# A change to a kernel

A Trainium2 kernel in Tile. Each change is traced through the code before it is run; then its result is given, and at the end why.

## The inputs

From the reference program:

~~~python
kernel_name = 'mk_gnn_ffn_d2_gnn_r16_6a7632'
~~~

The reference program's inputs, by name, type and shape:

~~~text
x: float32 [3125, 256]
src: int32 [50000]
dst: int32 [50000]
L0_gnn_W: float32 [256, 512]
L0_gnn_b: float32 [256]
L0_ffn_Wg: float32 [8, 256]
L0_ffn_bg: float32 [8]
L0_ffn_W1: float32 [8, 1024, 256]
L0_ffn_b1: float32 [8, 1024]
L0_ffn_W2: float32 [8, 256, 1024]
L0_ffn_b2: float32 [8, 256]
L1_gnn_W1: float32 [256, 256]
L1_gnn_W2: float32 [256, 256]
L1_gnn_b: float32 [256]
L1_ffn_router_w: float32 [8, 256]
L1_ffn_w1: float32 [8, 256, 256]
L1_ffn_b1: float32 [8, 256]
L1_ffn_w2: float32 [8, 256, 256]
L1_ffn_b2: float32 [8, 256]
~~~

## The kernel

This version passes the check below. Parts that the changes do not touch are left out, as marked.

~~~python
from contextlib import ExitStack
import concourse.bass as bass
import concourse.tile as tile
from concourse import mybir
from concourse.masks import make_identity
from concourse._compat import with_exitstack
F32 = mybir.dt.float32
F16 = mybir.dt.float16
BF16 = mybir.dt.bfloat16
I32 = mybir.dt.int32
AF = mybir.ActivationFunctionType
OP = mybir.AluOpType
AX = mybir.AxisListType
P = 128
D = 256
N = 3125
T = (N + P - 1) // P
LAST = N - (T - 1) * P
E = 50000
# ... lines 20 to 26 stand in the diff
GC = 20
NK = (E + T * (P - 1)) // P
KC = 416
NE = 8
H = 1024
HC = H // P
KD = D // P
EPS = 1e-5
assert NK <= KC
HALVES = ((0, 14), (14, T))
UNITS = (4, 3)
FIXED = [NE * u for u in UNITS]
SX = 2
XS = 10
def tokens(h):
    t0, t1 = HALVES[h]
    return min(t1 * P, N) - t0 * P
def extra(h):
    each = tokens(h) - UNITS[h] * P
    return max(min(-(-each // (SX * P)) * m, (2 * tokens(h) - m * (UNITS[h] * P - SX * P + 1)) // (SX * P))
               for m in range(1, NE + 1))
assert max(extra(h) for h in range(2)) <= XS
W = 4
GT = P // W
GW = (T * GT + P - 1) // P
SG = GT // 2
B = 32
NB = (E - P) // B + 2
BL = (E + B - 1) // B
def groups(n, size, first=0):
    return [(a, min(a + size, n)) for a in range(first, n, size)]
def run(steps):
    while True:
        try:
            next(steps)
        except StopIteration as end:
            return end.value
def pairs(ap, n):
    return ap[:, :, None, :].to_broadcast([P, ap.shape[1], n // 2, 2])
def in_pairs(ap):
    return ap.rearrange("p m (n i) -> p m n i", i=2)
def broadcast_rows(ap, n):
    return bass.AP(tensor=ap.tensor, offset=ap.offset, ap=[[0, P], [1, n]])
@with_exitstack
def gnn_ffn_kernel(ctx: ExitStack, tc: tile.TileContext, x, src_a, src_d, dst_d, dst_row,
                   gW, gb, fWg, fbg, fW1, fb1, fW2, fb2,
                   hW1, hW2, hb, rW, mw1, mb1, mw2, mb2, out):
    nc = tc.nc
    PSUM = bass.MemoryType.PSUM
    const = ctx.enter_context(tc.tile_pool(name="const", bufs=1))
    keep = ctx.enter_context(tc.tile_pool(name="keep", bufs=1))
    small = ctx.enter_context(tc.tile_pool(name="small", bufs=2))
    psum = ctx.enter_context(tc.tile_pool(name="psum", bufs=2, space=PSUM))
    dram = ctx.enter_context(tc.tile_pool(name="dram", bufs=1, space=bass.MemoryType.DRAM))
    def bank(shape, dtype, tag, bufs=2):
        return psum.tile(shape, dtype, tag=tag, name=tag, bufs=bufs)
    ENGINES = {mybir.EngineType.PE, mybir.EngineType.DVE, mybir.EngineType.Activation,
               mybir.EngineType.Pool, mybir.EngineType.SP}
    in_order = ExitStack()
    in_order.enter_context(tc.manual_schedule(engines=ENGINES))
    X = keep.tile([P, T, D], F32)
    si_all = keep.tile([P, CD], I32)
    nc.sync.dma_start(out=si_all, in_=src_d)
    for a, b in groups(T - 1, 6):
        nc.sync.dma_start(out=X[:, a:b, :], in_=x[a * P:b * P, :].rearrange("(t p) d -> p t d", p=P))
    di_all = keep.tile([P, CD], I32)
    nc.sync.dma_start(out=di_all, in_=dst_d)
    iota_i = const.tile([P, KC], I32)
    nc.gpsimd.iota(iota_i, pattern=[[1, KC]], base=0, channel_multiplier=0)
    ident = const.tile([P, P], F32)
# ... lines 97 to 104 stand in the diff
    nc.gpsimd.iota(rowi, pattern=[[1, 2]], base=0, channel_multiplier=2)
    upwardi = const.tile([P, NE], I32)
    nc.gpsimd.iota(upwardi, pattern=[[-1, NE]], base=NE, channel_multiplier=0)
    before_f = const.tile([P, NE, NE], F32)
    nc.gpsimd.memset(before_f, 1.0)
    nc.gpsimd.affine_select(out=before_f, in_=before_f, compare_op=OP.is_gt, fill=0.0, base=0,
                            pattern=[[1, NE], [-1, NE]], channel_multiplier=0)
    upper = const.tile([P, P], F32)
    nc.gpsimd.memset(upper, 1.0)
    nc.gpsimd.affine_select(out=upper, in_=upper, compare_op=OP.is_gt, fill=0.0, base=0,
                            pattern=[[1, P]], channel_multiplier=-1)
    eps = const.tile([P, 1], F32)
    nc.vector.memset(eps, EPS)
    zero_b = const.tile([P, 2 * D], BF16)
    nc.vector.memset(zero_b, 0.0)
    zeros = zero_b.bitcast(F32)
    nc.vector.memset(X[:, T - 1, :], 0.0)
    nc.sync.dma_start(out=X[:LAST, T - 1, :], in_=x[(T - 1) * P:, :])
    nf = (BL + P - 1) // P
    fi = keep.tile([P, nf], I32)
    nc.vector.memset(fi, 1 << 20)
    iota_f = const.tile([P, KC], F32)
    iota_h = const.tile([P, KC], F16)
    iota_b = const.tile([P, P], BF16)
    before = const.tile([P, NE, NE], BF16)
    upper_b = const.tile([P, P], BF16)
    tile1 = const.tile([P, T, 2], BF16)
    ones_f = const.tile([P, P], F32)
    ones_b = const.tile([P, 1], BF16)
    all_b = const.tile([P, P], BF16)
    row2 = const.tile([P, 2], F32)
    upward = const.tile([P, NE], F32)
    real = const.tile([P, 1], F32)
    node = const.tile([P, T], F32)
    def constants():
        nc.vector.tensor_copy(iota_f, iota_i)
        nc.vector.tensor_copy(iota_h, iota_i)
        nc.vector.tensor_copy(iota_b, iota_i[:, :P])
        nc.vector.tensor_copy(before, before_f)
        nc.vector.tensor_copy(upper_b, upper)
        nc.vector.tensor_copy(tile1, iota_i[:, 1:T + 1, None].to_broadcast([P, T, 2]))
        nc.vector.memset(ones_f, 1.0)
        nc.vector.memset(ones_b, 1.0)
        nc.vector.memset(all_b, 1.0)
        nc.vector.tensor_copy(row2, rowi)
        nc.vector.tensor_copy(upward, upwardi)
        nc.vector.tensor_scalar(real, row2[:, 0:1], float(2 * LAST), None, OP.is_lt)
        nc.vector.tensor_copy(node, nodei)
    of_first = ExitStack()
    fconst = of_first.enter_context(tc.tile_pool(name="fconst", bufs=1, side="right", reuse_waits="tile"))
    gWo = fconst.tile([P, KD, D + 2 * NE], F32)
    nc.scalar.dma_start(out=gWo[:, :, :D], in_=gW[:D, :].rearrange("(k p) o -> p k o", p=P))
    gWn = fconst.tile([P, KD, D + NE], F32)
    nc.scalar.dma_start(out=gWn[:, :, :D], in_=gW[D:, :].rearrange("(k p) o -> p k o", p=P))
    gbc = fconst.tile([P, KD], F32)
    nc.scalar.dma_start(out=gbc, in_=bass.AP(tensor=gb.tensor, offset=gb.offset, ap=[[1, P], [P, KD]]))
    gbt = fconst.tile([P, D], F32)
    nc.scalar.dma_start(out=gbt, in_=broadcast_rows(gb, D))
    fWgt = const.tile([P, KD, NE], F32)
    nc.scalar.dma_start(out=fWgt, in_=fWg.rearrange("(k p) e -> p k e", p=P))
    fbgt = const.tile([P, NE], F32)
    nc.scalar.dma_start(out=fbgt, in_=broadcast_rows(fbg, NE))
    nc.scalar.dma_start(out=fi[:, :nf - 1], in_=bass.AP(tensor=dst_row.tensor, offset=dst_row.offset,
                                                        ap=[[B, P], [B * P, nf - 1]]))
    nc.scalar.dma_start(out=fi[:BL - (nf - 1) * P, nf - 1:],
                        in_=bass.AP(tensor=dst_row.tensor, offset=dst_row.offset + (nf - 1) * B * P,
                                    ap=[[B, BL - (nf - 1) * P], [1, 1]]))
    hW1t = const.tile([P, KD, D], F32)
    nc.scalar.dma_start(out=hW1t, in_=hW1.rearrange("(k p) o -> p k o", p=P))
    hW2t = const.tile([P, KD, D], F32)
    nc.scalar.dma_start(out=hW2t, in_=hW2.rearrange("(k p) o -> p k o", p=P))
    hbt = const.tile([P, D], F32)
    nc.scalar.dma_start(out=hbt, in_=broadcast_rows(hb, D))
    rWt = const.tile([P, KD, NE], F32)
    nc.scalar.dma_start(out=rWt, in_=rW.rearrange("(k p) e -> p k e", p=P))
    wtab = dram.tile([NB, 2, P], I32, name="wtab")
    deg = keep.tile([P, T], F32)
    has = keep.tile([P, T], F32)
    nbr = keep.tile([P, T], I32)
    chunk = keep.tile([P, T], I32)
# ... lines 185 to 199 left out
    ztab = dram.tile([T * P, D + NE], F32, name="ztab")
    mvx = fconst.tile([P, T, 2], F32)
    dev = fconst.tile([P, T], F32)
    gates = fconst.tile([P, 2, NE], F32)
    extra = fconst.tile([P, T, 2 * NE], F32)
    pre = fconst.tile([P, T, NE], F32)
    minus = fconst.tile([P, T], F32)
    hT = fconst.tile([P, T, KD, P], F32)
    def stat(src, mv, t):
        st = small.tile([P, 6], F32, tag="st", name="st", bufs=4)
        nc.vector.bn_stats(st, src)
        nc.vector.bn_aggr(mv[:, t, :], st)
    def root(mv, t0, t1):
        nc.scalar.activation(dev[:, t0:t1] if mv is mvx else mv[:, t0:t1, 1], mv[:, t0:t1, 1], AF.Sqrt, bias=eps)
    def scales(mv, t0, t1):
        nc.vector.reciprocal(mv[:, t0:t1, 1], dev[:, t0:t1] if mv is mvx else mv[:, t0:t1, 1])
        nc.vector.scalar_tensor_tensor(minus[:, t0:t1], mv[:, t0:t1, 0], -1.0, mv[:, t0:t1, 1], OP.mult, OP.mult)
    def normed_by_act(dst, src, mv, t):
        nc.scalar.activation(dst, src, AF.Identity, bias=minus[:, t:t + 1], scale=mv[:, t, 1:2])
    def gate_products(pool):
        WT = pool.tile([P, 2, KD, KD, P], F32, name="WT", bufs=1)
        for w, W in enumerate((gWo, gWn)):
            pt = bank([P, KD, KD, P], F32, "tr")
            for k in range(KD):
                for o in range(KD):
                    nc.tensor.transpose(pt[:, k, o, :], W[:, k, o * P:(o + 1) * P], ident)
            nc.scalar.copy(WT[:, w], pt)
        nc.scalar.copy(gWo[:, :, D + NE:], fWgt)
        yield
        yield
        for w, W in enumerate((gWo, gWn)):
            pg = bank([P, KD, NE], F32, "y")
            for k in range(KD):
                for o in range(KD):
                    nc.tensor.matmul(pg[:, k, :], WT[:, w, k, o, :], fWgt[:, o, :], start=(o == 0),
                                     stop=(o == KD - 1))
            nc.scalar.copy(W[:, :, D:D + NE], pg)
            yield
        ps = bank([P, 2, NE], F32, "y")
        for k in range(KD):
            nc.tensor.matmul(ps[:, 0, :], ones_f, fWgt[:, k, :], start=(k == 0), stop=(k == KD - 1))
        for k in range(KD):
            nc.tensor.matmul(ps[:, 1, :], gbc[:, k:k + 1].to_broadcast([P, P]), fWgt[:, k, :], start=(k == 0),
                             stop=(k == KD - 1))
        nc.scalar.copy(gates, ps)
    turning, ready = {}, {}
    def turn_x(t):
        if t < T:
            pt = bank([P, KD, P], F32, "tr")
            for k in range(KD):
                nc.tensor.transpose(pt[:, k, :], ready[t][:, k * P:(k + 1) * P], ident)
            nc.scalar.copy(hT[:, t], pt)
    def times_w(pool, t):
        if 0 <= t < T:
            po = bank([P, D + NE], F32, "y")
            for k in range(KD):
                nc.tensor.matmul(po, hT[:, t, k, :], gWn[:, k, :], start=(k == 0), stop=(k == KD - 1))
            if t % 2 == 0:
                turning["z"] = pool.tile([P, 2, D + NE], F32, name="zs", bufs=4)
            nc.scalar.copy(turning["z"][:, t % 2, :], po)
            if t % 2 or t == T - 1:
                a = t - t % 2
                nc.sync.dma_start(out=ztab[a * P:(t + 1) * P, :].rearrange("(t p) d -> p t d", p=P),
                                  in_=turning["z"][:, :t + 1 - a, :])
    of_norm = ExitStack()
    xp = of_norm.enter_context(tc.tile_pool(name="front", bufs=1, side="right", reuse_waits="tile"))
    def norm_x(t):
        if t < T:
            ready[t] = xp.tile([P, D], F32, name="xn", bufs=15)
            normed_by_act(ready[t], X[:, t, :], mvx, t)
    def plus_bias(engine, t):
        engine.tensor_add(X[:, t, :], X[:, t, :], gbt)
    with tc.tile_pool(name="edges", bufs=2, reuse_waits="tile") as ep:
        WR = NB // 120
        assert WR * 120 == NB
        wrows = ep.tile([120, WR, 2, P], I32, bufs=1)
        for i, a in enumerate((src_a, dst_row)):
            def edges(first, dims):
                return bass.AP(tensor=a.tensor, offset=a.offset + first, ap=dims + [[1, P]])
            nc.sync.dma_start(out=wrows[:119, :, i, :], in_=edges(0, [[WR * B, 119], [B, WR]]))
# ... lines 280 to 313 stand in the diff
        parts_e = groups(CD, P)
        def edge_rows(a, b):
            pe = bank([P, 2, P], F32, "y")
            nc.tensor.transpose(pe[:b - a, 0, :], sf[:, a:b], ident)
            nc.tensor.transpose(pe[:b - a, 1, :], df[:, a:b], ident)
# ... lines 319 to 345 stand in the diff
                nc.vector.tensor_copy(sf, si_all)
                nc.vector.tensor_scalar(df, di_all, lanef, None, OP.add)
            hot, tiles = hots.pop(g)
# ... lines 349 to 359 stand in the diff
            if g >= lag:
                turn_x(g - lag)
                times_w(xp, g - lag - 1)
            if g % 2 == 0 and g:
                for t in (g - 2, g - 1):
                    norm_x(t)
                    plus_bias(nc.gpsimd, t)
            if g == NG - 2:
                nc.sync.dma_start(out=wtab.rearrange("(p r) i l -> p r i l", p=120), in_=wrows)
            if g > 1 and clears and next(clears[0], 0) == 0:
                clears.pop(0)
        scales(mvx, NG - 1, NG)
        scales(mvx, half, T)
        expo = ep.tile([P, NG, T], I32, bufs=1)
        nc.vector.tensor_scalar(expo, sums[:, :, 1, :].bitcast(I32), 23, None, OP.logical_shift_right)
        gbase = ep.tile([P, NG], F32, bufs=1)
        nc.vector.tensor_scalar(gbase, iota_f[:, :NG], 256.0, None, OP.mult)
        key = ep.tile([P, NG, T], F32, bufs=1)
        nc.vector.scalar_tensor_tensor(key, expo, 0.5, gbase[:, :, None].to_broadcast([P, NG, T]),
                                       OP.is_gt, OP.mult)
        nc.vector.tensor_add(key, key, expo)
        last = ep.tile([P, T], F32, bufs=1)
        nc.vector.tensor_reduce(last, key.rearrange("p g t -> p t g"), AX.X, OP.max)
        lasti = ep.tile([P, T], I32, bufs=1)
        nc.vector.tensor_copy(lasti, last)
        group = ep.tile([P, T], I32, bufs=1)
        nc.vector.tensor_scalar(group, lasti, 8, None, OP.logical_shift_right)
        nc.vector.tensor_scalar(lasti, lasti, 255, None, OP.bitwise_and)
        nc.vector.tensor_scalar(lasti, lasti, -3.0, 0.0, OP.add, OP.max)
        nc.vector.tensor_scalar(lasti, lasti, 3, None, OP.logical_shift_right)
        nc.vector.scalar_tensor_tensor(chunk, group, float(GE), lasti, OP.mult, OP.add)
        nc.vector.tensor_scalar(has, last, 0.5, None, OP.is_gt)
        nc.vector.tensor_reduce(deg, sums[:, :, 0, :].rearrange("p g t -> p t g"), AX.X, OP.add)
        nc.vector.tensor_scalar(deg, deg, 1.0, None, OP.max)
        for t in range(NG, T + 1):
            norm_x(t - 1)
            if t <= HALVES[0][1]:
                plus_bias(nc.gpsimd, t - 1)
            turn_x(t - NG + BESIDE)
            times_w(xp, t - NG + BESIDE - 1)
        for t in range(T + 1 - NG + BESIDE, T + 1):
            turn_x(t)
            times_w(xp, t - 1)
        nc.scalar.activation(deg, deg, AF.Sqrt)
        assert not any(next(c, 1) is None for c in clears)
    of_norm.close()
    def norm_stats(get, tiles_, tag, mv=None):
        n = len(tiles_)
        if mv is None:
            mv = small.tile([P, T, 2], F32, tag="mv" + tag, name="mv" + tag)
        for i, t in enumerate(tiles_):
            st = small.tile([P, 6], F32, tag="st", name="st", bufs=4)
            nc.vector.bn_stats(st, get(t))
            nc.vector.bn_aggr(mv[:, i, :], st)
        nc.scalar.activation(mv[:, :n, 1], mv[:, :n, 1], AF.Sqrt, bias=eps)
        nc.vector.reciprocal(mv[:, :n, 1], mv[:, :n, 1])
        return mv
    def normed(dst, src, mv, i):
        nc.vector.tensor_scalar(dst, src, mv[:, i, 0:1], mv[:, i, 1:2], OP.subtract, OP.mult)
    def last_edges(gp, t, bufs):
        er = gp.tile([P, 2, P], F32, name="er", bufs=bufs)
        nc.gpsimd.indirect_dma_start(
            out=er.rearrange("p i l -> p (i l)"), out_offset=None, in_=etab.rearrange("c i l -> c (i l)"),
            in_offset=bass.IndirectOffsetOnAxis(ap=chunk[:, t:t + 1], axis=0))
        return er
    def pick_edge(pick, i, er, t):
        nc.vector.scalar_tensor_tensor(pick[:, i, :], er[:, 0, :], node[:, t:t + 1], er[:, 1, :],
                                       OP.is_equal, OP.mult)
    def neighbours(gp, pick, t0, t1):
        pmax = gp.tile([P, 5], F32, name="pmax", bufs=2)
        nc.vector.tensor_reduce(pmax[:, :t1 - t0], pick[:, :t1 - t0], AX.X, OP.max)
        nc.vector.tensor_copy(nbr[:, t0:t1], pmax[:, :t1 - t0])
        nc.vector.tensor_scalar(nbr[:, t0:t1], nbr[:, t0:t1], (1 << 12) - 1, None, OP.bitwise_and)
    def near_z(gp, t, bufs):
        z = gp.tile([P, D + NE], F32, name="near", bufs=bufs)
        nc.gpsimd.indirect_dma_start(
            out=z, out_offset=None, in_=ztab,
            in_offset=bass.IndirectOffsetOnAxis(ap=nbr[:, t:t + 1], axis=0))
        return z
    def plus_own(t, by_act):
# ... lines 440 to 450 left out
    def gate_of_own(gp, t0, t1):
# ... lines 452 to 455 left out
        nc.vector.tensor_tensor(part, mvx[:, t0:t1, 0:1].to_broadcast(shape),
# ... lines 457 to 476 left out
    def rank_steps(rp, rank, score, a, b):
# ... lines 478 to 484 left out
        nc.vector.tensor_tensor(tie, other, mine, OP.is_equal)
# ... lines 486 to 522 left out
    def route_steps(r, rp, h, pl, layer, sc=None):
# ... lines 524 to 540 left out
        if r.by_expert:
# ... lines 542 to 545 left out
            nc.vector.tensor_tensor(best, back, lowest[:, :, None].to_broadcast([P, n, NE]), OP.is_equal)
# ... lines 547 to 636 left out
        elif layer == 1:
# ... lines 638 to 640 left out
    def list_steps(r, rp, h, layer, c0, c1):
# ... lines 642 to 646 left out
        qi = rp.tile([P, 2, n], I32, name="qi")
        nc.vector.tensor_scalar(qi, ati, P - 1, None, OP.bitwise_and)
        qb = rp.tile([P, 2, n, 2], BF16, name="qb")
        nc.vector.tensor_copy(qb, qi[:, :, :, None].to_broadcast([P, 2, n, 2]))
        nc.vector.tensor_scalar(qi, ati, 7, None, OP.arith_shift_right)
        cb = rp.tile([P, 2, n, 2], BF16, name="cb")
        nc.vector.tensor_scalar(cb, qi[:, :, :, None].to_broadcast([P, 2, n, 2]), -float(c0), None, OP.add)
        kinds = 5 if r.adds else 2
        if kinds > 2:
            wb = rp.tile([P, 3, 2, n, 2], BF16, name="wb")
            rest = r.weight
            for k in range(3):
                nc.vector.tensor_copy(wb[:, k], rest[:, :, :, None].to_broadcast([P, 2, n, 2]))
                if k < 2:
                    left = rp.tile([P, 2, n], F32, name="left", bufs=2)
                    nc.vector.tensor_sub(left, rest, wb[:, k, :, :, 0])
# ... lines 663 to 670 left out
        for i, a, b in parts:
# ... lines 672 to 674 left out
            nc.vector.tensor_tensor(in_pairs(lane[:, :m]), pairs(qb[:, i, a:b], P),
                                    in_pairs(iota_b[:, None, :].to_broadcast([P, m, P])), OP.is_equal)
            yield
            col = rp.tile([P, min(r.part, n), kinds, nl], BF16, name="col", bufs=2)
            nc.vector.tensor_tensor(in_pairs(col[:, :m, 1, :]), pairs(cb[:, i, a:b], nl),
                                    in_pairs(iota_b[:, None, :nl].to_broadcast([P, m, nl])), OP.is_equal)
            for k in range(2, kinds):
                nc.vector.tensor_tensor(in_pairs(col[:, :m, k, :]), in_pairs(col[:, :m, 1, :]),
                                        wb[:, k - 2, i, a:b, None, :].to_broadcast([P, m, nl // 2, 2]), OP.mult)
            nc.vector.tensor_tensor(in_pairs(col[:, :m, 0, :]), in_pairs(col[:, :m, 1, :]),
# ... lines 685 to 781 left out
    def experts(fp, sets, routed, tabs, weights, nh, act, beside=(), fresh=False, loaded=None, now=None,
# ... lines 783 to 846 left out
        with tc.manual_schedule(engines=ENGINES):
# ... lines 848 to 857 left out
            for k, (h, e, x) in enumerate(sets):
# ... lines 859 to 864 left out
                for c in range(nh):
# ... lines 866 to 871 left out
                    nc.scalar.activation(hid[:, c, :n * P], ph[:, :n * P], act, bias=bt[:, 0, c:c + 1])
# ... lines 873 to 877 left out
                for j in range(n):
# ... lines 879 to 895 left out
                    else:
                        nc.scalar.activation(y, y, AF.Identity, scale=to[2])
# ... lines 898 to 909 left out
    def results(fp, h, ytab, t0, t1, bufs=2):
# ... lines 911 to 944 left out
    def windows():
        with tc.tile_pool(name="windows", bufs=1, reuse_waits="tile") as wp:
# ... lines 947 to 949 left out
            nc.gpsimd.iota(firsti, pattern=[[W, GW * P]], base=0, channel_multiplier=0)
# ... lines 951 to 977 left out
            nc.gpsimd.iota(group, pattern=[[P, GW]], base=0, channel_multiplier=1)
# ... lines 979 to 991 left out
            nc.vector.tensor_tensor(of, of, group[:, :, None].to_broadcast([P, GW, P]), OP.is_equal)
# ... lines 993 to 1005 left out
            for r in range(W):
                same = wp.tile([P, GW, P], F32)
                nc.vector.tensor_scalar(same, lowf, float(r - W), None, OP.is_equal)
# ... lines 1009 to 1035 left out
    def count_edges(hp, t0, t1):
# ... lines 1037 to 1039 left out
        def make(i):
            if i < 2 * t1:
                mine = slice(i * n, (i + 1) * n)
                hq = hp.tile([P, n, P], BF16, name="hq")
                nc.vector.tensor_tensor(in_pairs(hq), pairs(qs[:, mine], P),
                                        in_pairs(iota_b[:, None, :].to_broadcast([P, n, P])), OP.is_equal)
                hc = hp.tile([P, n, C], BF16, name="hc")
                nc.vector.tensor_tensor(in_pairs(hc), pairs(cs[:, mine], C),
                                        in_pairs(iota_b[:, None, :C].to_broadcast([P, n, C])), OP.is_equal)
# ... lines 1049 to 1076 left out
    with tc.tile_pool(name="ffn", bufs=2, reuse_waits="tile") as fp:
# ... lines 1078 to 1083 left out
        with tc.tile_pool(name="gnn", bufs=2, reuse_waits="tile") as gp:
# ... lines 1085 to 1091 left out
            def near(t0, t1):
                for t in range(t0, t1):
                    plus_near(t, near_z(gp, t, 8))
                    stat(X[:, t, :], mv2, t)
            def finish(t0, t1):
                scales(mv2, t0, t1)
# ... lines 1098 to 1118 left out
            root(mv2, 0, 5)
# ... lines 1120 to 1127 left out
            root(mv2, 5, 10)
# ... lines 1129 to 1133 left out
            root(mv2, 10, n)
# ... lines 1135 to 1153 left out
        def first_layer_rest():
            with tc.tile_pool(name="gnn_b", bufs=2, reuse_waits="tile") as gp:
# ... lines 1156 to 1182 left out
                for t0, t1 in spans:
                    for t in range(t0, t1):
                        plus_near(t, z[t])
                        stat(X[:, t, :], mv2, t)
# ... lines 1187 to 1190 left out
                    root(mv2, t0, t1)
# ... lines 1192 to 1201 left out
        def beside_first():
            yield from first_layer_rest()
            of_edges.close()
            with tc.tile_pool(name="route", bufs=1, reuse_waits="tile") as rp:
# ... lines 1206 to 1209 left out
            with tc.tile_pool(name="onehots", bufs=2, reuse_waits="tile") as hp:
# ... lines 1211 to 1227 left out
        def combine_and_split(h):
            for t0, t1 in groups(HALVES[h][1], 2, HALVES[h][0]):
# ... lines 1230 to 1240 left out
                nc.scalar.activation(mv[:, :, 1], mv[:, :, 1], AF.Sqrt, bias=eps)
# ... lines 1242 to 1275 left out
    def dense_steps(gp, t, s, feat, some, emb, sq):
# ... lines 1277 to 1295 left out
        junk = gp.tile([P, D], F32, name="junk", bufs=1)
        yield
        nc.scalar.activation(junk, emb, AF.Square, accum_out=sq)
# ... lines 1299 to 1312 left out
    def spare_rows(pool):
        spares.clear()
        for h in range(2):
            each = pool.tile([P, FIXED[h] + XS * SX], I32, name=f"spare{h}", bufs=1)
            base = HALVES[1 - h][0] * P
            nc.gpsimd.iota(each[:, :FIXED[h]].rearrange("p (e u) -> p e u", e=NE), pattern=[[0, NE], [P, UNITS[h]]],
                           base=base, channel_multiplier=1)
            nc.gpsimd.iota(each[:, FIXED[h]:].rearrange("p (e u) -> p e u", e=XS), pattern=[[0, XS], [P, SX]],
                           base=base, channel_multiplier=1)
            spares.append(each)
    def to_the_end():
# ... lines 1324 to 1327 left out
        gp = finishing.enter_context(tc.tile_pool(name="prod", bufs=1, reuse_waits="tile"))
        sp = finishing.enter_context(tc.tile_pool(name="score2", bufs=1, reuse_waits="tile"))
        with tc.tile_pool(name="ahead2", bufs=2, reuse_waits="tile") as ap2:
# ... lines 1331 to 1344 left out
            def finish_steps(t, s):
# ... lines 1346 to 1365 left out
                if h == 0 and t1 == HALVES[0][1]:
                    with tc.tile_pool(name="route2", bufs=1, reuse_waits="tile") as rp:
# ... lines 1368 to 1408 left out
                to = rp.tile([P, 2, n], F32, name="to")
# ... lines 1410 to 1436 left out
            pairs = groups(T, 2)
            for n, batch in enumerate([pairs[:4]] + [[p] for p in pairs[4:]]):
# ... lines 1439 to 1459 left out
                for a, b in batch:
                    for t in range(a, b):
# ... lines 1462 to 1465 left out
                        if due and t < T - 2:
                            with tc.tile_pool(name="place", bufs=1, reuse_waits="tile") as rp:
# ... lines 1468 to 1473 left out
        def beside_third():
            yield from finish_steps(T - 1, last)
            with tc.tile_pool(name="place", bufs=1, reuse_waits="tile") as rp:
# ... lines 1477 to 1479 left out
            with tc.tile_pool(name="route3", bufs=1, reuse_waits="tile") as rp:
# ... lines 1481 to 1494 left out
        def beside_fourth():
# ... lines 1496 to 1498 left out
            with tc.tile_pool(name="behind", bufs=1, reuse_waits="tile") as zp:
# ... lines 1500 to 1546 left out
        with fits.Else():
            with tc.tile_pool(name="ffn2", bufs=3, reuse_waits="tile") as fp:
                spare_rows(fp)
                routed2[1].by_place = False
                for h in range(2):
                    routed2[h].adds = True
                    with tc.tile_pool(name="route4", bufs=1, reuse_waits="tile") as rp:
                        extra_sets(rp, h, routed2[h], 2)
                    experts(fp, extras_of(h), routed2, tabs2, weights2, KD, AF.Gelu)
    def to_the_end_by_edges():
        with tc.tile_pool(name="ffn", bufs=2, reuse_waits="tile") as fp:
            combine_all(cp, 1, routed1[1], tabs1[1][1], False)
            for h in range(2):
                with tc.tile_pool(name="route4", bufs=1, reuse_waits="tile") as rp:
# ... lines 1561 to 1563 left out
        with tc.tile_pool(name="sorted", bufs=1) as op:
# ... lines 1565 to 1567 left out
            with tc.tile_pool(name="sort", bufs=1) as sp:
                def work(tag, dtype, n=CD):
                    return sp.tile([P, KC], dtype, tag=tag, name=tag)[:, :n]
                def sort_steps():
# ... lines 1572 to 1577 left out
                    hot = sp.tile([P, CD, T], BF16)
                    pcnt = bank([T, CD], F32, "sa", 1)
                    for a, b in groups(CD, 4 * GC):
                        n = b - a
                        nc.vector.tensor_tensor(hot[:, a:b], tb[:, a:b, None].to_broadcast([P, n, T]),
                                                iota_b[:, None, :T].to_broadcast([P, n, T]), OP.is_equal)
                        for c in range(a, b):
                            nc.tensor.matmul(pcnt[:, c:c + 1], hot[:, c, :], ones_b, start=True, stop=True)
# ... lines 1586 to 1615 left out
                    base = work("f3", F32)[:T]
                    nc.vector.tensor_sub(base, run, cnt)
                    nc.vector.tensor_scalar(base, base, start, None, OP.add)
                    place = work("f4", F32)
                    for i, (a, b) in enumerate(groups(CD, GC)):
                        n = b - a
                        spread = sp.tile([T, GC, T], F32, bufs=2)
                        nc.vector.tensor_tensor(spread[:, :n], base[:, a:b, None].to_broadcast([T, n, T]),
                                                ident[:T, None, :T].to_broadcast([T, n, T]), OP.mult)
                        pr = bank([P, GC, T], F32, "tr")
                        nc.tensor.matmul(pr[:, :n], upper_b, hot[:, a:b], start=True, stop=False)
                        nc.tensor.matmul(pr[:, :n], ones_f[:T, :], spread[:, :n], start=False, stop=True)
                        mine = sp.tile([P, GC, T], F32, bufs=2)
                        nc.vector.tensor_tensor(mine[:, :n], pr[:, :n], hot[:, a:b], OP.mult)
# ... lines 1630 to 1651 left out
                    for c in range(CD):
                        a1 = sp.tile([P, P], F16, bufs=3)
                        nc.vector.tensor_scalar(a1, iota_h[:, :P], to_lane[:, c:c + 1], one[:, c:c + 1],
                                                OP.is_equal, OP.mult)
                        a2 = sp.tile([P, P], F16, bufs=3)
                        nc.vector.tensor_scalar(a2, iota_h[:, :P], to_lane[:, c:c + 1], two[:, c:c + 1],
                                                OP.is_equal, OP.mult)
                        kh = sp.tile([P, KC], F16, bufs=3)
                        nc.vector.tensor_scalar(kh, iota_h, to_chunk[:, c:c + 1], None, OP.is_equal)
# ... lines 1661 to 1670 left out
            with tc.tile_pool(name="gnn2", bufs=1) as gp:
# ... lines 1672 to 1685 left out
                for k0, k1 in groups(NK, GK):
                    _, at = nc.values_load_multi_w_load_instructions(
                        dtile[0:1, k0:k1], engines=[mybir.EngineType.DVE], min_val=0, max_val=T - 1,
                        skip_runtime_bounds_check_because="a count of tiles, held to T - 1")
                    for k in range(k0, k1):
# ... lines 1691 to 1695 left out
                        nc.vector.tensor_scalar(to, iota_f[:, :P], local[:, k:k + 1], None, OP.is_equal)
# ... lines 1697 to 1711 left out
        with tc.tile_pool(name="spares", bufs=1, reuse_waits="tile") as pool:
            spare_rows(pool)
            routed2 = []
            for h, (a, b) in enumerate(HALVES):
                with tc.tile_pool(name="score2", bufs=2, reuse_waits="tile") as sp, tc.tile_pool(name="route2", bufs=1, reuse_waits="tile") as rp:
# ... lines 1717 to 1722 left out
            with tc.tile_pool(name="ffn2", bufs=3, reuse_waits="tile") as fp:
# ... lines 1724 to 1774 left out
~~~

## The check

Each version is built for the chip and then run in the instruction-level simulator with its race detector on. The run must end, and the outputs must be finite and agree with the reference within bounds. A version can fail by a data race, a semaphore race, a deadlock, NaN or inf, wrong values, a read of memory that it has not written, or a refusal by the build. The simulator fills memory that was never written with NaN and refuses most reads of bytes that still belong to an earlier tile. Tile gives a tile its slot at its first write; tiles of one tag take their slots in the order in which the code first writes them, while other ready work may be reordered; a deadlock over slots is found when the kernel is built. The race detector takes semaphore waits and drains, with what follows from them, as order. Queue order serves between TensorE's matmuls and transposes, except in the row-tile case below; on another engine it does not order a compute instruction's write after an earlier compute instruction's read, whatever the distance. It also counts as data races, when nothing orders them, two engines on one PSUM bank and 32-partition quadrant, reads included; two matmuls from different row tiles of one tiling mode into one bank and quadrant; and two Pool instructions in which different Q7 cores both read or both write the same 16 partitions, the cores being counted from each operand's start partition. A wait on an engine's compute instruction covers its earlier compute instructions. Most reads of SBUF or PSUM bytes last written under another tensor's name are refused, padding included.

## Change 1, to the kernel above

~~~diff
--- before.py
+++ after.py
@@ -20,7 +20,7 @@
 LA = 1
 CD = (E + P - 1) // P
 GE = 31
-GP = GE + 1
+TP = T + T % 2
 NG = (CD + GE - 1) // GE
 BESIDE = 10
 OWN_AT = (2, 3, 4, 6, 7)
@@ -97,8 +97,8 @@
     make_identity(nc, ident)
     lanei = const.tile([P, 1], I32)
     nc.gpsimd.iota(lanei, pattern=[[0, 1]], base=0, channel_multiplier=1 << 12)
-    wexp = const.tile([P, GP], I32)
-    nc.gpsimd.iota(wexp, pattern=[[8, GP]], base=3, channel_multiplier=0)
+    wexp = const.tile([P, GE], I32)
+    nc.gpsimd.iota(wexp, pattern=[[8, GE]], base=3, channel_multiplier=0)
     nodei = const.tile([P, T], I32)
     nc.gpsimd.iota(nodei, pattern=[[P, T]], base=0, channel_multiplier=1)
     rowi = const.tile([P, 2], I32)
@@ -280,34 +280,34 @@
             nc.sync.dma_start(out=wrows[119:, :WR - 1, i, :], in_=edges(119 * WR * B, [[1, 1], [B, WR - 1]]))
             nc.sync.dma_start(out=wrows[119:, WR - 1, i, :], in_=edges(E - P, [[1, 1]]))
         clears = [c for h in range(2) for c in (clear_steps(tabs1[h][1]),)]
-        spread = ep.tile([P, P, GP], BF16, bufs=1)
-        nc.vector.tensor_copy(spread, iota_i[:, :P, None].to_broadcast([P, P, GP]))
-        nc.vector.tensor_scalar(wexp[:, GE:], wexp[:, GE:], 0, None, OP.mult)
+        iota_2 = ep.tile([P, P], BF16, bufs=1)
+        nc.vector.tensor_copy(iota_2, iota_i[:, :P])
         nc.vector.tensor_scalar(wexp, wexp, 23, None, OP.logical_shift_left)
-        wb = ep.tile([P, GP], BF16, bufs=1)
-        nc.vector.tensor_copy(wb, wexp.bitcast(F32))
+        wb = ep.tile([P, GE, 2], BF16, bufs=1)
+        nc.vector.tensor_copy(wb, wexp.bitcast(F32)[:, :, None].to_broadcast([P, GE, 2]))
         qi = ep.tile([P, NG * GE], I32, bufs=1)
         nc.vector.memset(qi[:, CD:], 0)
         ri = ep.tile([P, NG * GE], I32, bufs=1)
         nc.vector.memset(ri[:, CD:], -1)
-        qb = ep.tile([P, NG, GP], BF16, bufs=1)
-        nc.vector.memset(qb, 0.0)
-        rb = ep.tile([P, NG, GP], BF16, bufs=1)
-        nc.vector.memset(rb, -1.0)
         nc.vector.tensor_scalar(qi[:, :CD], si_all, P - 1, None, OP.bitwise_and)
         nc.vector.tensor_scalar(ri[:, :CD], si_all, 7, None, OP.arith_shift_right)
-        nc.vector.tensor_copy(qb[:, :, :GE], qi.rearrange("p (g c) -> p g c", c=GE))
-        nc.vector.tensor_copy(rb[:, :, :GE], ri.rearrange("p (g c) -> p g c", c=GE))
+        qb = ep.tile([P, NG * GE, 2], BF16, bufs=1)
+        nc.vector.tensor_copy(qb, qi[:, :, None].to_broadcast([P, NG * GE, 2]))
+        rb = ep.tile([P, NG * GE, 2], BF16, bufs=1)
+        nc.vector.tensor_copy(rb, ri[:, :, None].to_broadcast([P, NG * GE, 2]))
         sums = ep.tile([P, NG, 2, T], F32, bufs=1)
         hots = {}
         def one_hots(g):
             if g < NG:
-                hot = ep.tile([P, P, GP], BF16, name="hot", bufs=3)
-                nc.vector.tensor_tensor(hot, qb[:, g, None, :].to_broadcast([P, P, GP]), spread, OP.is_equal)
-                tiles = ep.tile([P, 2, T, GP], BF16, name="tiles", bufs=3)
-                nc.vector.tensor_tensor(tiles[:, 0], rb[:, g, None, :].to_broadcast([P, T, GP]),
-                                        spread[:, :T, :], OP.is_equal)
-                nc.vector.tensor_tensor(tiles[:, 1], tiles[:, 0], wb[:, None, :].to_broadcast([P, T, GP]), OP.mult)
+                a, b = g * GE, (g + 1) * GE
+                hot = ep.tile([P, GE, P], BF16, name="hot", bufs=3)
+                nc.vector.tensor_tensor(in_pairs(hot), pairs(qb[:, a:b], P),
+                                        in_pairs(iota_2[:, None, :].to_broadcast([P, GE, P])), OP.is_equal)
+                tiles = ep.tile([P, GE, 2, TP], BF16, name="tiles", bufs=3)
+                nc.vector.tensor_tensor(in_pairs(tiles[:, :, 0, :]), pairs(rb[:, a:b], TP),
+                                        in_pairs(iota_2[:, None, :TP].to_broadcast([P, GE, TP])), OP.is_equal)
+                nc.vector.tensor_tensor(in_pairs(tiles[:, :, 1, :]), in_pairs(tiles[:, :, 0, :]), pairs(wb, TP),
+                                        OP.mult)
                 hots[g] = hot, tiles
         sf = ep.tile([P, CD], F32, bufs=1)
         df = ep.tile([P, CD], F32, bufs=1)
@@ -319,27 +319,32 @@
             et = ep.tile([P, 2, P], F32, name="et", bufs=4)
             nc.scalar.copy(et[:b - a], pe[:b - a])
             nc.sync.dma_start(out=etab[a:b], in_=et[:b - a])
-        def statistics(t):
-            if t < T:
-                stat(X[:, t, :], mvx, t)
+        sumx = ep.tile([P, T, 3], F32, bufs=1)
+        def sum_x(t):
+            if NG <= t < T:
+                junk = ep.tile([P, D], F32, name="junk", bufs=2)
+                nc.scalar.activation(junk, X[:, t, :], AF.Identity, accum_out=sumx[:, t, 0:1])
+                nc.gpsimd.tensor_scalar(sumx[:, t, 1:2], sumx[:, t, 0:1], -1.0 / D, None, OP.mult)
+                nc.gpsimd.tensor_scalar(mvx[:, t, 0:1], sumx[:, t, 0:1], 1.0 / D, None, OP.mult)
+        def square_x(t):
+            if NG <= t < T:
+                junk = ep.tile([P, D], F32, name="junk", bufs=2)
+                nc.scalar.activation(junk, X[:, t, :], AF.Square, bias=sumx[:, t, 1:2], accum_out=sumx[:, t, 2:3])
+                nc.gpsimd.tensor_scalar(mvx[:, t, 1:2], sumx[:, t, 2:3], 1.0 / D, None, OP.mult)
         one_hots(0)
         constants()
         one_hots(1)
         half = (NG + T) // 2
-        late = {NG - 2: (NG, half), NG - 1: (half, T)}
         lag = NG - BESIDE
         more = gate_products(ep)
         next(more)
         for g in range(NG):
             one_hots(g + 2)
-            statistics(g)
+            stat(X[:, g, :], mvx, g)
             if g % 2 == 0 and g:
                 scales(mvx, g - 2, g)
-            if g >= NG - 2:
-                for t in range(*late[g]):
-                    statistics(t)
-                if g == NG - 1:
-                    scales(mvx, *late[NG - 2])
+            if g == NG - 1:
+                scales(mvx, NG, half)
             if g == 1:
                 lanef = ep.tile([P, 1], F32, bufs=1)
                 nc.vector.tensor_copy(lanef, lanei)
@@ -349,11 +354,15 @@
             n = min(GE, CD - g * GE)
             pg = bank([P, 2, T], F32, "sb" if g % 2 else "sa", 1)
             for j in range(n):
-                nc.tensor.matmul(pg, hot[:, :, j], tiles[:, :, :, j], start=(j == 0), stop=(j == n - 1))
+                nc.tensor.matmul(pg, hot[:, j, :], tiles[:, j, :, :T], start=(j == 0), stop=(j == n - 1))
             root(mvx, g, g + 1)
-            if g >= NG - 2:
-                root(mvx, *late[g])
+            if g == NG - 2:
+                root(mvx, NG, half)
+            elif g == NG - 1:
+                root(mvx, half, T)
             nc.scalar.copy(sums[:, g], pg)
+            sum_x(NG + g - 1)
+            square_x(NG + g - 2)
             if 2 <= g < 2 + len(parts_e):
                 edge_rows(*parts_e[g - 2])
             next(more, None)
~~~

### Trace

1. The hunks, in the diff's order.
 - `GP` goes; `TP = T + T % 2` comes. T = 25, so TP = 26. CD = 391, GE = 31, NG = 13, half = 19, lag = 3.
 - `wexp` shrinks to [128, 31].
 - `spread` is replaced by `iota_2` [128, 128] BF16; `wb` becomes [P, 31, 2]; `qb` and `rb` become [P, 403, 2]; `hot` becomes [P, 31, 128] and `tiles` [P, 31, 2, 26], three slots each.
 - `statistics` is replaced by `sum_x` and `square_x`, with new tiles `sumx` [P, 25, 3] and `junk` (tag of two slots), ACT accumulations and Pool scalings into `mvx`.
 - In the loop, `stat` runs for t = g only; `scales` and `root` for tiles 13 to 24 are moved.
 - The matmul operands become `hot[:, j, :]` and `tiles[:, j, :, :T]`; `sum_x(NG + g - 1)` and `square_x(NG + g - 2)` follow the copy of `pg`.

2. Constants. Do the new operands get written before their reads? `iota_2` is copied from `iota_i[:, :P]`, which the iota fills. `wexp` holds 3 + 8c, c = 0..30, so at most 243; shifted left by 23 it is a float exponent, and `wb` doubles each power of two, exact in BF16. The old zero column 31 is gone, and so is its multiply. Nothing in the printed lines still names `spread` or `GP`.

3. `qi` and `ri`: columns 391 to 402 are set by the memsets, 0 to 390 by the two tensor_scalars. The memsets of `qb` and `rb` went because the copies now cover all 403 columns. The tail of `rb` is -1, which equals no iota value, so `tiles` is zero there. For g = 12 the slice is 372 to 403, exactly the end. Every byte is covered.

4. Shapes. `pairs(qb[:, a:b], P)` is [128, 31, 64, 2], and `in_pairs(hot)` is the same. `pairs(rb[:, a:b], TP)` is [128, 31, 13, 2], and `in_pairs(tiles[:, :, 0, :])` is 26 = 13 pairs. `pairs(wb, TP)` takes the 31 rows of `wb` and gives the same shape. Column 25 of `tiles` is computed and not read by the matmul, which takes `:T`. All shapes agree.

5. Matmul. `hot[:, j, :]` is [128, 128] contiguous; the moving operand is [128, 2, 25]; `pg` is [128, 2, 25] FP32, 200 bytes in one bank. Trip g = 0 runs j = 0..30; trip 12 runs 391 - 372 = 19 products with `start` on the first. The product for edge column c uses row c of both tensors, as the old layout did with its last index. The sums are unchanged in meaning.

6. Space. `spread` frees 128*32*2 = 8192 bytes per partition. `hot` falls from 8192 to 7936 per slot; `tiles` goes from 3200 to 3224. `qb` and `rb` double to 1612 each; `junk` adds 2048, `sumx` 300. The total falls.

7. Legality of the new instructions. `sum_x` uses an ACT Identity with `accum_out=sumx[:, t, 0:1]`; `square_x` uses Square with the SBUF bias `sumx[:, t, 1:2]`, which is -mean. Pool's tensor_scalars read and write SBUF only. The mean goes to `mvx[:, t, 0:1]` and the sum of squared deviations over D to `mvx[:, t, 1:2]`: a biased variance, matching what `bn_aggr` is used for. The formula holds.

8. Can `junk` deadlock? Each tile is written by ACT once and read by nobody; ACT alone takes the slots in its own program order, so a release always precedes the next request.

9. Who writes `mvx[:, t, 1]` for t = 13..24, and when? Running the loop by hand:
 - g = 0: `sum_x(12)` and `square_x(11)` are both rejected by `NG <= t < T`.
 - g = 1: `sum_x(13)`; `square_x(12)` rejected.
 - g = 2: `sum_x(14)`, `square_x(13)`.
 - g = 7: `sum_x(19)`, `square_x(18)`.
 - g = 11: `sum_x(23)`, `square_x(22)`.
 - g = 12: `sum_x(24)`, `square_x(23)`.
 The loop is `for g in range(NG)`, so `square_x(24)` is never called inside it, and the printed lines after the loop begin with `scales(mvx, NG - 1, NG)` and `scales(mvx, half, T)`; they call neither function. `mvx[:, 24, 1]` has no writer before its use.

10. Who reads it? At g = 11, `root(mvx, NG, half)` reads tiles 13 to 18; squares up to 21 were issued by g = 10, so that is covered. At g = 12, `root(mvx, half, T)` reads `mvx[:, 19:25, 1]`. It stands above `nc.scalar.copy(sums[:, g], pg)`, hence above that trip's `square_x(23)`. Issued so far: squares up to 22. So tiles 23 and 24 are read before any write in the code.

11. Could dependency tracking reorder this? The tracking follows code order, so the later Pool write to tile 23 is a write after the read, not its source. The ACT instruction in `root` also precedes the ACT square in a `manual_schedule` that keeps program order. For tile 24 no write of the variance exists in any order.

12. Did the removed code cover it? `statistics(t)` ran for `range(*late[NG - 1])` = 19..24 in trip 12 before `root(mvx, *late[g])`. That block is gone, and `stat` now covers only t = 0..12. No other printed line writes `mvx[:, 23:25, 1]` earlier: `mvx` is a fresh tile of `fconst`, which is the first printed pool on the right side, and it is not memset.

13. Consequence: `dev[:, 23:25]` is the square root of never-written bytes, which the simulator fills with NaN. `scales(mvx, half, T)` inverts them into the scale of nodes 2944 to 3124, `normed_by_act` spreads it into `ready` and `ztab`, and the outputs would follow. Tile 23's real variance is overwritten by that reciprocal too.

14. Other order. `scales(mvx, NG, half)` at g = 12 follows the root of g = 11. `plus_bias` on tiles 13 and up comes only after the loop, after the `X` reads in `sum_x`. Tile's semaphores join ACT and Pool on `sumx`. No race is seen.

15. Weighing: the one certain fault is the read by `root(mvx, half, T)` of variances for tiles 23 and 24 that nobody has written. It is met in trip 12, on every schedule. The build has no visible reason to refuse. The failure may be reported as NaN, since those bytes hold NaN, but the first event is the read of unwritten memory. The forecast is a failure by that read.

Verdict before the run: it reads memory that it has not written, or goes out of bounds (chance of passing: 3 in 100).

### Result

The version read memory that it had not written, or went out of bounds.

~~~text
RuntimeError: Attempt to read data for sbuf tensor mvx_160 (id: 48) accessed memory that's partially uninitialized
~~~

## Trying a fix

Steps 9 and 10 found it: in trip 12 `root(mvx, half, T)` reads `mvx` tiles 19 to 24, while `square_x(23)` comes below it and `square_x(24)` is never called. The refused read of `mvx_160` is "partially" uninitialized, as tiles 19 to 22 are written. A repair must issue both squares first.

~~~diff
--- before.py
+++ after.py
@@ -359,6 +359,4 @@
             if g == NG - 2:
                 root(mvx, NG, half)
-            elif g == NG - 1:
-                root(mvx, half, T)
             nc.scalar.copy(sums[:, g], pg)
             sum_x(NG + g - 1)
@@ -379,4 +377,6 @@
                 clears.pop(0)
         scales(mvx, NG - 1, NG)
+        square_x(T - 1)
+        root(mvx, half, T)
         scales(mvx, half, T)
         expo = ep.tile([P, NG, T], I32, bufs=1)
~~~

Squares 13 to 23 are issued in trips 2 to 12 and square 24 after the loop, following `sum_x(24)`; only then does the root read tiles 19 to 24, and `scales` follows it. No space is added. ACT then waits for Pool's scaling of tile 24, and Pool waits only for earlier ACT work, so no cycle appears. What remains is a fault that the first one hid, in the new layout or in the accumulations. Chance of passing: 90 in 100.

The patched version passed the check.

The run confirms that squares 23 and 24, issued before `root(mvx, half, T)`, cure the fault in the simulator; the patched version was not run on a chip. It gives up that root's place inside trip 12, ahead of the trip's later ACT work. The forecast's "Pool waits only for earlier ACT work" is false: `plus_bias(nc.gpsimd, t)` writes `X` after DVE's `stat` reads it, and reads the DMA-loaded `gbt`. The conclusion that no cycle appears still held: the patched version was built and ran to its end.

## Why change 1 failed

The check decides the case: a version can fail by a read of memory that it has not written, and, since Tile's tracking follows code order, a write later in the code cannot serve an earlier read. The old kernel was protected by `statistics(t)` over `late[g]`, which ran in the same trip before the root. A chip's results would be harmed too (not run): the scales of tiles 23 and 24 would come from leftover bytes.

The trace in hindsight. Step 9's hand run of the loop decided it, with steps 10 and 12. The patched version's pass supports steps 2 to 8 on indexing, shapes and space in the simulator, and the variance formula that step 7 assumed of `bn_aggr`.

False: step 1, "`scales` and `root` for tiles 13 to 24 are moved"; their trips and places stay, and only the statistics feeding them move. False: step 2, "Nothing in the printed lines still names `spread`"; `sort_steps` has its own `spread = sp.tile([T, GC, T], F32, bufs=2)`, a separate local, so no harm. Not exact: step 6, "`qb` and `rb` double to 1612 each"; each grows from 13 * 32 * 2 = 832 bytes to 1612, short of double, and the total still falls. The trace named no second fault.

To carry over. When a loop's statistics become delayed calls such as `square_x(NG + g - 2)`, work out the last index reached before the reader in the final trip, and check that it covers the reader's whole range.
